# A change to a kernel

A Trainium2 kernel in raw Bass. Each change is traced through the code before it is run; then its result is given, and at the end why.

## The inputs

From the reference program:

~~~python
kernel_name = 'mk_adaln_d2_jaxref_r4_12a803'
~~~

The reference program's inputs, by name, type and shape:

~~~text
L0_attn_x: float32 [4, 1024, 256]
L0_attn_Wq: float32 [256, 256]
L0_attn_bq: float32 [256]
L0_attn_Wk: float32 [256, 256]
L0_attn_bk: float32 [256]
L0_attn_Wv: float32 [256, 256]
L0_attn_bv: float32 [256]
L0_attn_Wo: float32 [256, 256]
L0_attn_bo: float32 [256]
L0_ffn_Wg: float32 [256, 256]
L0_ffn_bg: float32 [256]
L0_ffn_We: float32 [8, 256, 256]
L0_ffn_be: float32 [8, 256]
L0_c: float32 [4, 256]
L0_wmod: float32 [256, 1536]
L1_attn_W_qkv: float32 [256, 3072]
L1_attn_b_qkv: float32 [3072]
L1_attn_W_out: float32 [1024, 256]
L1_attn_b_out: float32 [256]
L1_ffn_ln1_w: float32 [256]
L1_ffn_c_attn_w: float32 [256, 768]
L1_ffn_c_proj_w: float32 [256, 256]
L1_ffn_ln2_w: float32 [256]
L1_ffn_router_w: float32 [256, 8]
L1_ffn_w1: float32 [256, 4096]
L1_ffn_w2: float32 [4096, 256]
L1_c: float32 [4, 256]
L1_wmod: float32 [256, 1536]
~~~

## The kernel

This version passes the check below. Parts that the changes do not touch are left out, as marked.

~~~python
from contextlib import ExitStack
import concourse.bass as bass
from concourse import mybir
F32 = mybir.dt.float32
BF16 = mybir.dt.bfloat16
U32 = mybir.dt.uint32
ALU = mybir.AluOpType
ACT = mybir.ActivationFunctionType
AX = mybir.AxisListType.X
P = 128
B = 4
N = 1024
D = 256
NT = N // P
KC = D // P
EPS = 1e-5
TOPK = 32
E = 8
# ... lines 19 to 21 left out
class Attn:
    def __init__(self, name, slot, head, topk, bias, mask):
        self.name, self.slot, self.topk, self.bias = name, slot, topk, bias
        self.hg = P // slot
# ... lines 26 to 32 stand in the diff
        self.chunk_at = [sum(self.chunks[:u]) for u in range(self.units + 1)]
    def unit(self, u):
        return u // self.hg, u % self.hg
A0 = Attn("a0", 32, 16, True, True, 0)
A1 = Attn("a1", 64, 64, False, True, 1)
A2 = Attn("a2", 32, 16, False, False, 0)
LNS = ["n0", "n1", "n2", "n3", "n4", "n5"]
class Chain:
    def __init__(self, eng, sem):
        self.eng, self.sem, self.n = eng, sem, 0
    def mark(self, ins):
        ins.then_inc(self.sem, 1)
        self.n += 1
        return self.n
    def need(self, n):
        self.eng.wait_ge(self.sem, n)
# ... lines 49 to 52 left out
def build(nc, x, ct, wmod, wqkv, bqk, bv, wo, bo, ffn_wg, ffn_bg, ffn_we, ffn_be, ln_w, router_w, w1, w2, out):
    ctx = ExitStack()
    with ctx:
        def sb(name, shape, dt=F32):
            return ctx.enter_context(nc.sbuf_tensor(name, shape, dt))
        def ps(name, shape, dt=F32):
            return ctx.enter_context(nc.psum_tensor(name, shape, dt))
        def sem(name):
            return ctx.enter_context(nc.semaphore(name))
        mod_dram = nc.dram_tensor("mod_rows", (B, 2, 6, D), F32, kind="Internal").ap()
        pA = [ps(f"pA{i}", [P, N]) for i in range(2)]
        pT = [ps(f"pT{i}", [P, 512]) for i in range(2)]
        pO = ps("pO", [P, N])
# ... lines 66 to 68 left out
        iota8 = sb("iota8", [P, E])
        mhalf = sb("mhalf", [P, NT])
        ctile = sb("ctile", [P, 2, KC, B])
# ... lines 72 to 85 stand in the diff
        bc = sb("bc", [P, 6, D])
        st = sb("st", [P, NT, 6])
# ... lines 88 to 111 stand in the diff
        ixf = sb("ixf", [P, NT, 2])
        gsm = sb("gsm", [P, NT, 8])
        gate = sb("gate", [P, NT, E])
        gate2 = sb("gate2", [P, NT, E])
        gT = sb("gT", [E, N])
        acc = [work[:, 1, i * D:(i + 1) * D] for i in range(4)]
        tmp = [sb(f"tmp{i}", [P, D]) for i in range(2)]
# ... lines 119 to 127 stand in the diff
        s_wld = sem("s_wld")
        s_mld = sem("s_mld")
        s_cexp = sem("s_cexp")
        s_csil = sem("s_csil")
        s_mmm = sem("s_mmm")
        s_mrow = sem("s_mrow")
        s_mst = sem("s_mst")
        s_bld = sem("s_bld")
        s_fmt = sem("s_fmt")
# ... lines 137 to 142 stand in the diff
        for n in LNS:
            ln[n] = {k: sem(f"{n}_{k}") for k in (
                "var",
                "rs",
                "xn",
# ... lines 148 to 155 stand in the diff
                "pj",
                "bs",
                "eqk",
                "ev",
                "s",
# ... lines 161 to 169 stand in the diff
                "be",
# ... lines 171 to 178 stand in the diff
            "se",
            "g",
# ... lines 181 to 187 left out
        m1 = {k: sem(f"m1_{k}") for k in (
# ... lines 189 to 194 left out
            "h",
            "ge",
# ... lines 197 to 202 stand in the diff
        def _(sp):
            sp.dma_start(ctile[:, :, :, :], ct).then_inc(s_mld, 16)
            for l in range(2):
                sp.dma_start(wm_sb[l], wmod[l].rearrange("(k p) n -> p k n", p=P)).then_inc(s_mld, 16)
# ... lines 207 to 214 stand in the diff
                (bo_bc[:, 1, :], bo[1].partition_broadcast(P)),
            ):
                sp.dma_start(dst, src).then_inc(s_wld, 16)
            for l in range(2):
                sp.wait_ge(s_mrow, l + 1)
                sp.dma_start(mod_dram[:, l],
                             modrow.rearrange("b (j d) -> b j d", j=6)).then_inc(s_mst, 16)
# ... lines 222 to 234 stand in the diff
                sp.dma_start(X[:, :, :], x[bass.ds(b, 1)].rearrange("a (t p) d -> p (a t) d", p=P))\
                  .then_inc(s_bld, 16)
# ... lines 237 to 241 left out
                prev = None
                for n, a in enumerate((A0, A1, A2)):
# ... lines 244 to 253 stand in the diff
                    sp.dma_start(w1_sb[par], w1[bass.ds(e, 1)].rearrange("a p k n -> (a p) k n"))\
                      .then_inc(m1["w%d" % par], 16)
# ... lines 256 to 258 left out
                with sp.Fori(0, E // 2 - 1) as ep:
                    it = b * (E // 2) + ep
                    sp.wait_ge(m1["y"], it * 2 * NT)
# ... lines 262 to 266 left out
                sp.wait_ge(s_fin, b + 1)
                sp.dma_start(out[bass.ds(b, 1)].rearrange("a (t p) d -> p (a t) d", p=P), X[:, :, :])\
                  .then_inc(s_out, 16)
            sp.wait_ge(s_out, B * 16)
        @block.gpsimd
        def _(pool):
            c = Chain(pool, s_const)
            c.mark(pool.memset(ident[:, :], 0.0))
# ... lines 275 to 282 stand in the diff
            c.mark(pool.affine_select(out=ident[:, :], in_=ident[:, :], compare_op=ALU.not_equal, fill=1.0,
                                      base=0, pattern=[[-1, P]], channel_multiplier=1))
            c.mark(pool.affine_select(out=identm[:, :], in_=identm[:, :], compare_op=ALU.not_equal, fill=80.0,
                                      base=0, pattern=[[-1, P]], channel_multiplier=1))
# ... lines 287 to 303 stand in the diff
                    half, c = idx // 2, idx % 2
                    act.wait_ge(s["tr"], b * 4 + idx + 1)
# ... lines 306 to 329 stand in the diff
                        act.wait_ge(s["s"], it * U + u + 1)
                        act.wait_ge(s["p"], it * U + max(u - 3, 0))
                        act.activation(ssb[:, u % 4, 0:w], pA[u % 2][:, 0:w], ACT.Copy).then_inc(s["cp"], 1)
                    def exp_topk(u):
                        i, j = a.unit(u)
                        w = (i + 1) * P
                        act.wait_ge(s["mx"], it * a.pairs + u // 2 + 1)
                        act.wait_ge(s["t"], it * CH + a.chunk_at[max(u - 3, 0)])
                        act.activation(pr[:, u % 4, 0:w], ssb[:, u % 4, 0:w], ACT.Exp,
                                       bias=nmax[:, u % 4:u % 4 + 1]).then_inc(s["e"], 1)
                    def exp_plain(u):
                        i, j = a.unit(u)
                        w = (i + 1) * P
                        act.wait_ge(s["s"], it * U + u + 1)
                        act.wait_ge(s["mx"], it * U + u + 1)
                        act.wait_ge(s["t"], it * CH + a.chunk_at[max(u - 3, 0)])
# ... lines 346 to 360 stand in the diff
                        for p in range(a.pairs):
                            for u in (2 * p, 2 * p + 1):
# ... lines 363 to 376 stand in the diff
            with act.Fori(0, B) as b:
# ... lines 378 to 384 left out
                act.wait_ge(f0["nm"], b + 1)
                for t in range(NT):
                    act.activation(lg[:, t, :], lg[:, t, :], ACT.Exp, bias=gsm[:, t, 0:1],
                                   accum_out=gsm[:, t, 1:2]).then_inc(f0["se"], 1)
# ... lines 389 to 406 left out
        def _(pe):
            pe.wait_ge(s_const, N_CONST)
            pe.wait_ge(s_csil, 1)
            for l in range(2):
                if l:
                    pe.wait_ge(s_mrow, 1)
                for c in range(3):
                    for k in range(KC):
# ... lines 415 to 421 stand in the diff
                    half, c = idx // 2, idx % 2
                    if c == 0:
                        pe.wait_ge(s["xn"], b * NT + 4 * half + 4)
                    if idx >= 2:
                        pe.wait_ge(s["ev"], b * 4 + idx - 1)
                    for t in range(4):
# ... lines 428 to 459 stand in the diff
                            pe.wait_ge(done, it * U + u - 1)
# ... lines 461 to 486 stand in the diff
                                sl = slice(j * a.slot, (j + 1) * a.slot)
                                mm = pe.matmul(pO[sl, i * P:i * P + P], vs[:, kb, sl],
                                               prT[:, u % 4, kb * P:kb * P + P],
                                               start=(kb == 0), stop=(kb == i))
                        mm.then_inc(s["pv"], 1)
# ... lines 492 to 516 left out
                    pe.wait_ge(done, it * U + U)
                    for i in range(NT):
                        for j in range(a.hg):
                            sl = slice(j * a.slot, (j + 1) * a.slot)
                            u = i * a.hg + j
                            mm = pe.matmul(pA[0][sl, i * P:i * P + P],
                                           rinv[:, u:u + 1].to_broadcast([P, a.slot]), ident[:, :],
                                           start=True, stop=True)
# ... lines 525 to 531 stand in the diff
                    for g in range(a.groups):
                        mm = pe.matmul(pT[t % 2][:, 0:D], oall[:, g, t * P:t * P + P], wo_sb[:, g, :],
                                       start=(g == 0), stop=(g == a.groups - 1))
                    mm.then_inc(s["y"], 1)
            with pe.Fori(0, B) as b:
# ... lines 537 to 543 left out
                for t in range(NT):
                    if t >= 2:
                        pe.wait_ge(f0["le"], b * NT + t - 1)
                    for k in range(KC):
                        mm = pe.matmul(pT[t % 2][:, 0:D], hT[:, k, t * P:t * P + P], wg[:, k, :],
                                       start=(k == 0), stop=(k == KC - 1))
                    mm.then_inc(f0["lg"], 1)
                pe.wait_ge(f0["g"], b + 1)
                for t in range(NT):
# ... lines 553 to 558 stand in the diff
                    pe.matmul(pT[t % 2][:, 0:D], gT[:, t * P:t * P + P], be[:, :], start=True, stop=True)\
                      .then_inc(f0["yb"], 1)
                    for half in range(2):
                        if t >= 1:
                            pe.wait_ge(f0["yc"], b * 2 * NT + 2 * t + half - 1)
                        for e2 in range(2):
                            e = 4 * half + 2 * e2
                            for k in range(KC):
                                mm = pe.matmul(pA[half][:, e2 * 512:e2 * 512 + 512], hT[:, k, t * P:t * P + P],
# ... lines 568 to 612 left out
        def _(v):
# ... lines 614 to 620 left out
            for l in range(2):
# ... lines 622 to 630 left out
                for j in (2, 5):
# ... lines 632 to 638 left out
                    n = ch.mark(v.scalar_tensor_tensor(out=r, in0=modsgn, scalar=-1.0, in1=modtmp, op0=ALU.add,
                                                       op1=ALU.mult))
# ... lines 641 to 647 stand in the diff
                at0 = ch.n
                for t in range(NT):
                    ch.mark(v.bn_stats(st[:, t, :], src[:, t, :]))
                for t in range(NT):
                    ch.need(at0 + t + 1)
                    k = ch.mark(v.bn_aggr(mv[:, t, :], st[:, t, :]))
                ch.need(k)
                v.tensor_scalar(ve[:, :], mv[:, :, 1], EPS, None, ALU.add).then_inc(s["var"], 1)
                for t in range(NT):
                    if t == 0:
                        v.wait_ge(s["rs"], b + 1)
                    v.tensor_scalar(xn[:, t, :], src[:, t, :], mv[:, t, 0:1], rstd[:, t:t + 1],
                                    ALU.subtract, ALU.mult).then_inc(s["xn"], 1)
            def attention(a, b):
# ... lines 662 to 678 stand in the diff
                        w = (i + 1) * P
                        last = {}
                        for u in us:
# ... lines 682 to 687 stand in the diff
                        for r in range(TOPK // 8 - 1):
                            for u in us:
                                ch.need(last[u])
                                src = ssb[:, u % 4, 0:w] if r == 0 else work[:, u % 2, 0:w]
                                last[u] = ch.mark(v.match_replace(
                                    out=work[:, u % 2, 0:w], in_to_replace=vals[:, u % 4, 8 * r:8 * r + 8],
# ... lines 694 to 710 stand in the diff
                        v.wait_ge(s["e"], it * U + max(u - 3, 0))
                        v.tensor_reduce(nmax[:, u % 4:u % 4 + 1], pA[u % 2][:, 0:w], AX, ALU.max,
# ... lines 713 to 719 stand in the diff
                            v.wait_ge(s["pv"], it * a.pairs + max(u // 2 - 1, 0))
                            v.tensor_copy(prT[:, u % 4, c * 512:c * 512 + w], pT[q % 2][:, 0:w])\
# ... lines 722 to 731 stand in the diff
                            if u + 1 < U:
                                rowmax(u + 1)
                            out_of_psum(u)
                        v.wait_ge(s["e"], it * U + U)
# ... lines 736 to 742 stand in the diff
                s = at[a.name]
# ... lines 744 to 885 left out
def kernel(**inp):
# ... lines 887 to 889 left out
    def slots(w, slot):
        w = np.asarray(w)
        d = w.shape[-1] // 16
        w = w.reshape(w.shape[:-1] + (16, d))
        if d < slot:
            pad = np.zeros(w.shape[:-1] + (slot - d,), w.dtype)
            w = np.concatenate([w, pad], axis=-1)
        return w.reshape(w.shape[:-2] + (16 * slot // P, P))
# ... lines 898 to 903 stand in the diff
    qkv = a["L1_attn_W_qkv"].reshape(D, 3, N)
    bqkv = a["L1_attn_b_qkv"].reshape(3, N)
    cat = a["L1_ffn_c_attn_w"].reshape(D, 3, D)
    arr = {
# ... lines 908 to 919 stand in the diff
        "wo2": out_weights(a["L1_ffn_c_proj_w"], 32),
# ... lines 921 to 941 left out
~~~

## The check

Each version is built for the chip and then run in the instruction-level simulator with its race detector on. The run must end, and the outputs must be finite and agree with the reference within bounds. A version can fail by a data race, a semaphore race, a deadlock, NaN or inf, wrong values, a read of memory that it has not written, or a refusal by the build. The simulator fills memory that was never written with NaN and refuses most reads of bytes that still belong to an earlier tile. The race detector takes semaphore waits and drains, with what follows from them, as order. Queue order serves between TensorE's matmuls and transposes, except in the row-tile case below; on another engine it does not order a compute instruction's write after an earlier compute instruction's read, whatever the distance. It also counts as data races, when nothing orders them, two engines on one PSUM bank and 32-partition quadrant, reads included; two matmuls from different row tiles of one tiling mode into one bank and quadrant; and two Pool instructions in which different Q7 cores both read or both write the same 16 partitions, the cores being counted from each operand's start partition. A wait on an engine's compute instruction covers its earlier compute instructions. Most reads of SBUF or PSUM bytes last written under another tensor's name are refused, padding included.

## Change 1, to the kernel above

~~~diff
--- before.py
+++ after.py
@@ -26,7 +26,7 @@
         self.groups = 16 // self.hg
         self.scale = float(head) ** -0.5
         self.mask = mask
-        self.q_at = 0 if slot == 32 else 4
+        self.narrow = head == 16
         self.units = NT * self.hg
         self.pairs = self.units // 2
         self.chunks = [(i // 4 + 1) for i in range(NT) for _ in range(self.hg)]
@@ -72,14 +72,12 @@
         csig = sb("csig", [P, 2, KC, B])
         wg = sb("wg", [P, KC, D])
         bg_bc = sb("bg_bc", [P, D])
-        we = sb("we", [P, KC, E, D])
         be = sb("be", [E, D])
         lnw = sb("lnw", [P, 2, KC])
         rw = sb("rw", [P, KC, E])
         bo_bc = sb("bo_bc", [P, 2, D])
         X = sb("X", [P, NT, D])
         Z = sb("Z", [P, NT, D])
-        xn = sb("xn", [P, NT, D])
         hT = sb("hT", [P, KC, N])
         fmr = sb("fmr", [P, P])
         fm = sb("fm", [P, 2, 6, KC])
@@ -88,24 +86,41 @@
         mv = sb("mv", [P, NT, 2])
         ve = sb("ve", [P, NT])
         rstd = sb("rstd", [P, NT])
-        wq = sb("wq", [P, KC, 3 * P])
         bqk_sb = sb("bqk_sb", [P, 2])
         bq_s = sb("bq_s", [P, 1])
         bv_bc = sb("bv_bc", [P, P])
+        stack = sb("stack", [P, 2, 16, N], BF16)
+        bqk_n = sb("bqk_n", [P, 2, KC])
+        bq_n = sb("bq_n", [P, KC])
         wo_sb = sb("wo_sb", [P, 8, D])
-        qm = sb("qm", [P, 6, N])
-        kT = sb("kT", [P, N])
+        bv_n = sb("bv_n", [P, 4 * P])
         vs = sb("vs", [P, NT, P])
-        oall = sb("oall", [P, 8, N])
+        oall_n = sb("oall_n", [P, 4, N])
+        vall = oall_n[:, :, :].rearrange("p g (t d) -> p g t d", d=P)
+        first_half = stack[:, 0, :, :].rearrange("p h n -> p (h n)").bitcast(F32)
+        we = first_half[:, 0:4096].rearrange("p (k e n) -> p k e n", k=KC, e=E)
+        qm = first_half[:, 4096:4096 + 2 * N].rearrange("p (j n) -> p j n", j=2)
+        kT = first_half[:, 6144:6144 + N]
+        wq = first_half[:, 7168:7168 + KC * 3 * P].rearrange("p (k n) -> p k n", k=KC)
+        oall_w = stack[:, 1, :, :].rearrange("p h n -> p (h n)").bitcast(F32).rearrange("p (g n) -> p g n", g=8)
         ssb = sb("ssb", [P, 4, N])
         work = sb("work", [P, 2, N])
         pr = sb("pr", [P, 4, N])
         prT = sb("prT", [P, 4, N])
+        keep = sb("keep", [P, 2, N], BF16)
+        junk = sb("junk", [P, N], BF16)
+        thr = sb("thr", [P, 2])
+        ones2 = sb("ones2", [P, 2])
         vals = sb("vals", [P, 4, TOPK])
         nmax = sb("nmax", [P, 4])
         rsum = sb("rsum", [P, 32])
         rinv = sb("rinv", [P, 32])
         rbc = work[:, 0, :]
+        xn = work[:, :, :].rearrange("p a (t d) -> p (a t) d", d=D)
+        wqn = prT[:, :, :].rearrange("p a n -> p (a n)")[:, 0:KC * N].rearrange("p (k n) -> p k n", k=KC)
+        full = ssb
+        part = pr[:, :, :].rearrange("p a n -> p (a n)").bitcast(BF16).rearrange("p (x n) -> p x n", n=N)
+        lowp = work[:, :, :].rearrange("p a n -> p (a n)").bitcast(BF16).rearrange("p (x n) -> p x n", n=N)
         lg = ssb[:, 0:2, :].rearrange("p a (t d) -> p (a t) d", d=D)
         v8 = sb("v8", [P, NT, 8])
         ix8 = sb("ix8", [P, NT, 8], U32)
@@ -119,9 +134,9 @@
         H = [pr[:, 2 * i:2 * i + 2, :].rearrange("p a (f n) -> p (a f) n", n=512) for i in range(2)]
         w1_sb = [ssb[:, i, :].rearrange("p (k f) -> p k f", k=KC) for i in range(2)]
         w2_sb = [ssb[:, 2 + i, :].rearrange("p (k f) -> p k f", k=FC) for i in range(2)]
-        wm_sb = [oall[:, 3 * i:3 * i + 3, :].rearrange("p a n -> p (a n)").rearrange("p (k n) -> p k n", k=KC)
+        wm_sb = [oall_w[:, 3 * i:3 * i + 3, :].rearrange("p a n -> p (a n)").rearrange("p (k n) -> p k n", k=KC)
                  for i in range(2)]
-        modrow = oall[0:B, 6:8, :].rearrange("p a n -> p (a n)")[:, 0:6 * D]
+        modrow = oall_w[0:B, 6:8, :].rearrange("p a n -> p (a n)")[:, 0:6 * D]
         modtmp = ssb[0:B, 0, 0:D]
         modsgn = ssb[0:B, 1, 0:D]
         s_const = sem("s_const")
@@ -137,6 +152,7 @@
         s_fm = sem("s_fm")
         s_fin = sem("s_fin")
         s_out = sem("s_out")
+        s_qz = sem("s_qz")
         dv = sem("dv")
         ac = sem("ac")
         ln = {}
@@ -148,8 +164,12 @@
                 "tr",
                 "ev",
             )}
+        only = {"narrow": ("wn", "pn", "fn", "hn", "rn", "st", "vn", "vw", "vg"), "wide": ("w", "eqk", "ev"),
+                "topk": ("cp", "th", "k", "p", "rs"), "plain": (), "bias": ("bs",)}
         at = {}
         for a in (A0, A1, A2):
+            without = only["wide" if a.narrow else "narrow"] + (() if a.topk else only["topk"])\
+                + (() if a.bias else only["bias"])
             at[a.name] = {k: sem(f"{a.name}_{k}") for k in (
                 "w",
                 "wo",
@@ -161,9 +181,22 @@
                 "cp",
                 "mx",
                 "e",
+                "wn",
+                "pn",
+                "fn",
+                "hn",
+                "rn",
+                "st",
+                "vn",
+                "vw",
+                "vg",
+                "th",
+                "k",
                 "p",
+                "rs",
                 "t",
                 "te",
+                "te2",
                 "pv",
                 "ri",
                 "bc",
@@ -171,8 +204,9 @@
                 "o",
                 "y",
                 "x",
-            )}
+            ) if k not in without}
         f0 = {k: sem(f"f0_{k}") for k in (
+            "w",
             "lg",
             "le",
             "nm",
@@ -197,6 +231,9 @@
             "y",
             "z",
         )}
+        N_WLD = 16 * 9
+        TERMS = ((0, 0), (0, 1), (1, 0), (0, 2), (2, 0), (1, 1))
+        KROWS = 16 * len(TERMS)
         gw_d = {a.name: wqkv[n] for n, a in enumerate((A0, A1, A2))}
         block = ctx.enter_context(nc.Block())
         @block.sync
@@ -207,8 +244,9 @@
             for dst, src in (
                 (wg[:, :, :], ffn_wg.rearrange("(k p) n -> p k n", p=P)),
                 (bg_bc[:, :], ffn_bg.partition_broadcast(P)),
-                (we[:, :, :, :], ffn_we),
                 (be[:, :], ffn_be),
+                (bqk_n[:, :, :], bqk[0]),
+                (bv_n[:, :], bv[0].partition_broadcast(P)),
                 (lnw[:, :, :], ln_w),
                 (rw[:, :, :], router_w.rearrange("(k p) n -> p k n", p=P)),
                 (bo_bc[:, 0, :], bo[0].partition_broadcast(P)),
@@ -222,13 +260,12 @@
             sp.wait_ge(s_mst, 32)
             def group_weights(a, g):
                 s = at[a.name]
-                sp.dma_start(wq[:, :, :], gw_d[a.name][bass.ds(g, 1)].rearrange("a p k n -> (a p) k n"))\
+                sp.dma_start(wq, gw_d[a.name][bass.ds(g, 1)].rearrange("a p k n -> (a p) k n"))\
                   .then_inc(s["w"], 16)
                 if a.bias:
-                    i = 0 if a is A0 else 1
-                    sp.dma_start(bqk_sb[:, :], bqk[i][bass.ds(g, 1)].rearrange("a p n -> (a p) n"))\
+                    sp.dma_start(bqk_sb[:, :], bqk[1][bass.ds(g, 1)].rearrange("a p n -> (a p) n"))\
                       .then_inc(s["w"], 16)
-                    sp.dma_start(bv_bc[:, :], bv[i][bass.ds(g, 1)].partition_broadcast(P)
+                    sp.dma_start(bv_bc[:, :], bv[1][bass.ds(g, 1)].partition_broadcast(P)
                                  .rearrange("p a n -> p (a n)")).then_inc(s["w"], 16)
             with sp.Fori(0, B) as b:
                 sp.wait_ge(s_out, b * 16)
@@ -244,10 +281,27 @@
                     if prev is not None:
                         sp.wait_ge(at[prev.name]["y"], b * NT + NT)
                     sp.dma_start(wo_sb[:, 0:a.groups, :], wo[n]).then_inc(at[a.name]["wo"], 16)
-                    group_weights(a, 0)
-                    with sp.Fori(0, a.groups - 1) as g:
-                        sp.wait_ge(at[a.name]["s"], (b * a.groups + g) * a.units + 1)
-                        group_weights(a, g + 1)
+                    if a.narrow:
+                        s = at[a.name]
+                        sp.dma_start(wqn, wqkv[n]).then_inc(s["wn"], 16)
+                        for c in range(KC):
+                            sp.wait_ge(s["rn"], (b * KC + c + 1) * 4)
+                            sp.wait_ge(s["hn"], (b * KC + c + 1) * 4)
+                            for side in range(2):
+                                for t, term in enumerate(TERMS):
+                                    q = 2 * c + side
+                                    src = lowp[:, q, :] if term[side] == 2 else part[:, 2 * q + term[side], :]
+                                    for hh in range(8):
+                                        sp.dma_start(stack[16 * t:16 * t + 16, side, 8 * c + hh, :],
+                                                     src[16 * hh:16 * hh + 16, :]).then_inc(s["st"], 16)
+                    else:
+                        group_weights(a, 0)
+                        with sp.Fori(0, a.groups - 1) as g:
+                            sp.wait_ge(at[a.name]["s"], (b * a.groups + g) * a.units + 1)
+                            group_weights(a, g + 1)
+                    if a is A0:
+                        sp.wait_ge(at["a0"]["y"], b * NT + NT)
+                        sp.dma_start(we, ffn_we).then_inc(f0["w"], 16)
                     prev = a
                 sp.wait_ge(m1["df"], b + 1)
                 def expert(par, e):
@@ -275,8 +329,8 @@
             c.mark(pool.memset(identm[:, :], 0.0))
             c.mark(pool.memset(tri[:, :, :], 0.0))
             c.mark(pool.memset(mhalf[:, :], -0.5))
-            c.mark(pool.memset(qm[:, :, :], 0.0))
             c.mark(pool.memset(fmr[:, :], 0.0))
+            c.mark(pool.memset(ones2[:, :], 1.0))
             c.mark(pool.iota(iota8[:, :], pattern=[[1, E]], base=0, channel_multiplier=0,
                              allow_small_or_imprecise_dtypes=True))
             c.need(c.n)
@@ -287,17 +341,55 @@
             for m, value in ((0, -(2.0 ** 90)), (1, -125.0)):
                 c.mark(pool.affine_select(out=tri[:, m, :], in_=tri[:, m, :], compare_op=ALU.is_ge, fill=value,
                                           base=0, pattern=[[-1, P]], channel_multiplier=1))
+            def norm(n, b):
+                pool.wait_ge(ln[n]["var"], b + 1)
+                pool.tensor_tensor(rstd[:, :], ve[:, :], mhalf[:, :], ALU.pow).then_inc(ln[n]["rs"], 1)
+            def narrow(a, b):
+                s = at[a.name]
+                U, CH = a.units, a.chunk_at[-1]
+                with pool.Fori(0, a.groups) as g:
+                    it = b * a.groups + g
+                    steps = 1 + (a.pairs if a.topk else 0)
+                    pool.wait_ge(s["vn"], b * 4 + 4)
+                    pool.wait_ge(s["pv"], it * a.pairs)
+                    pool.wait_ge(s["vw"], it * steps)
+                    pool.tensor_tensor(thr[:, :], ones2[:, :], ones2[:, :], ALU.mult).then_inc(s["vw"], 1)
+                    pool.tensor_copy(vs[:, :, :], vall[:, bass.ds(g, 1), :, :].rearrange("p a t d -> p (a t) d")).then_inc(s["vg"], 1)
+                    if a.topk:
+                        def select(p):
+                            us = (2 * p, 2 * p + 1)
+                            w = (a.unit(us[0])[0] + 1) * P
+                            pool.wait_ge(s["th"], it * U + 2 * p + 2)
+                            pool.wait_ge(s["vw"], it * steps + 1 + p)
+                            pool.tensor_tensor(thr[:, :], vals[:, us[0] % 4:us[0] % 4 + 2, TOPK - 1], ones2[:, :],
+                                               ALU.mult).then_inc(s["vw"], 1)
+                            for u in us:
+                                pool.tensor_scalar(keep[:, u % 2, 0:w], ssb[:, u % 4, 0:w],
+                                                   vals[:, u % 4, TOPK - 1:TOPK], None, ALU.is_ge)\
+                                    .then_inc(s["k"], 1)
+                            for u in us:
+                                pool.wait_ge(s["k"], it * U + u + 1)
+                                pool.wait_ge(s["e"], it * U + u + 1)
+                                pool.tensor_tensor(pr[:, u % 4, 0:w], keep[:, u % 2, 0:w], pr[:, u % 4, 0:w],
+                                                   ALU.mult).then_inc(s["p"], 1)
+                        for p in range(a.pairs):
+                            select(p)
             with pool.Fori(0, B) as b:
-                for n in LNS:
-                    pool.wait_ge(ln[n]["var"], b + 1)
-                    pool.tensor_tensor(rstd[:, :], ve[:, :], mhalf[:, :], ALU.pow).then_inc(ln[n]["rs"], 1)
+                norm("n0", b)
+                narrow(A0, b)
+                norm("n1", b)
+                pool.memset(qm, 0.0).then_inc(s_qz, 1)
+                for n in LNS[2:5]:
+                    norm(n, b)
+                narrow(A2, b)
+                norm("n5", b)
         N_CONST = 11
         @block.scalar
         def _(act):
             chain = Chain(act, ac)
             act.wait_ge(s_mld, 48)
             act.activation(csig[:, :, :, :], ctile[:, :, :, :], ACT.Exp, scale=-1.0).then_inc(s_cexp, 1)
-            act.wait_ge(s_wld, 16 * 8)
+            act.wait_ge(s_wld, N_WLD)
             def norm(n, b, scale, shift):
                 s = ln[n]
                 for idx in range(4):
@@ -306,24 +398,47 @@
                     act.activation(hT[:, c, half * 512:half * 512 + 512], pT[idx % 2][:, :], ACT.Identity,
                                    scale=scale[:, c:c + 1],
                                    bias=shift[:, c:c + 1] if shift is not None else 0.0).then_inc(s["ev"], 1)
+            def project_narrow(a, b):
+                s = at[a.name]
+                if a.bias:
+                    act.mul(bq_n[:, :], bqk_n[:, 0, :], a.scale).then_inc(s["bs"], 1)
+                    act.wait_ge(s["bs"], b + 1)
+                for c in range(KC):
+                    for x in range(2):
+                        q = 2 * c + x
+                        act.wait_ge(s["pn"], b * 4 + q + 1)
+                        bias = (bq_n if x == 0 else bqk_n[:, 1, :])[:, c:c + 1] if a.bias else 0.0
+                        act.activation(full[:, q, :], pA[x][:, :], ACT.Identity, scale=a.scale if x == 0 else 1.0,
+                                       bias=bias).then_inc(s["fn"], 1)
+                    for x in range(2):
+                        q = 2 * c + x
+                        act.wait_ge(s["fn"], b * 4 + q + 1)
+                        act.activation(part[:, 4 * c + 2 * x, :], full[:, q, :], ACT.Copy).then_inc(s["hn"], 1)
+                    for x in range(2):
+                        q = 2 * c + x
+                        act.wait_ge(s["rn"], b * 8 + 4 * c + x + 1)
+                        act.activation(part[:, 4 * c + 2 * x + 1, :], full[:, q, :], ACT.Copy).then_inc(s["hn"], 1)
             def attention(a, b):
                 s = at[a.name]
                 U, CH = a.units, a.chunk_at[-1]
                 nw = 48 if a.bias else 16
+                if a.narrow:
+                    project_narrow(a, b)
                 with act.Fori(0, a.groups) as g:
                     it = b * a.groups + g
-                    act.wait_ge(s["w"], it * nw + nw)
-                    if a.bias:
+                    if not a.narrow:
+                        act.wait_ge(s["w"], it * nw + nw)
                         act.mul(bq_s[:, :], bqk_sb[:, 0:1], a.scale).then_inc(s["bs"], 1)
                         act.wait_ge(s["bs"], it + 1)
-                    act.wait_ge(s["pj"], it * 3 + 1)
-                    for j in range(a.hg):
-                        sl = slice(j * a.slot, (j + 1) * a.slot)
-                        act.activation(qm[sl, a.q_at + j, :], pA[0][sl, :], ACT.Identity, scale=a.scale,
-                                       bias=bq_s[sl, :] if a.bias else 0.0).then_inc(s["eqk"], 1)
-                    act.wait_ge(s["pj"], it * 3 + 2)
-                    act.activation(kT[:, :], pA[1][:, :], ACT.Identity,
-                                   bias=bqk_sb[:, 1:2] if a.bias else 0.0).then_inc(s["eqk"], 1)
+                        act.wait_ge(s_qz, b + 1)
+                        act.wait_ge(s["pj"], it * 3 + 1)
+                        for j in range(a.hg):
+                            sl = slice(j * a.slot, (j + 1) * a.slot)
+                            act.activation(qm[sl, j, :], pA[0][sl, :], ACT.Identity, scale=a.scale,
+                                           bias=bq_s[sl, :]).then_inc(s["eqk"], 1)
+                        act.wait_ge(s["pj"], it * 3 + 2)
+                        act.activation(kT, pA[1][:, :], ACT.Identity, bias=bqk_sb[:, 1:2])\
+                           .then_inc(s["eqk"], 1)
                     def copy(u):
                         i, j = a.unit(u)
                         w = (i + 1) * P
@@ -346,15 +461,20 @@
                         act.activation(pr[:, u % 4, 0:w], pA[u % 2][:, 0:w], ACT.Exp,
                                        bias=nmax[:, u % 4:u % 4 + 1],
                                        accum_out=rsum[:, u:u + 1]).then_inc(s["e"], 1)
-                    def out_of_psum(u):
+                    def out_of_psum(u, first):
                         i, j = a.unit(u)
-                        for c in range(a.chunks[u]):
+                        for c in range(first, a.chunks[u]):
                             q = a.chunk_at[u] + c
                             w = min(i + 1 - 4 * c, 4) * P
                             act.wait_ge(s["t"], it * CH + q + 1)
                             act.wait_ge(s["pv"], it * a.pairs + max(u // 2 - 1, 0))
                             act.activation(prT[:, u % 4, c * 512:c * 512 + w], pT[q % 2][:, 0:w], ACT.Copy)\
-                               .then_inc(s["te"], 1)
+                               .then_inc(s["te"] if c == 0 else s["te2"], 1)
+                    def row_sum(u):
+                        w = (a.unit(u)[0] + 1) * P
+                        act.wait_ge(s["p"], it * U + u + 1)
+                        act.activation(junk[:, 0:w], pr[:, u % 4, 0:w], ACT.Copy,
+                                       accum_out=rsum[:, u:u + 1]).then_inc(s["rs"], 1)
                     if a.topk:
                         for u in range(4):
                             copy(u)
@@ -363,14 +483,19 @@
                                 exp_topk(u)
                             if p >= 1:
                                 for u in (2 * p - 2, 2 * p - 1):
-                                    out_of_psum(u)
+                                    row_sum(u)
                                     if u + 4 < U:
                                         copy(u + 4)
+                                    out_of_psum(u, 0)
                         for u in (U - 2, U - 1):
-                            out_of_psum(u)
+                            row_sum(u)
+                            out_of_psum(u, 0)
                     else:
                         for u in range(U):
                             exp_plain(u)
+                            if u >= 1:
+                                out_of_psum(u - 1, 1)
+                        out_of_psum(U - 1, 1)
                     act.wait_ge(s["bc"], it + 1)
                     act.wait_ge(s["o"], it)
                     act.activation(rbc, pA[0][:, :], ACT.Copy).then_inc(s["be"], 1)
@@ -415,7 +540,7 @@
                         mm = pe.matmul(pA[c // 2][0:B, c % 2 * 512:c % 2 * 512 + 512], csig[:, l, k, :],
                                        wm_sb[l][:, k, c * 512:c * 512 + 512], start=(k == 0), stop=(k == KC - 1))
                 mm.then_inc(s_mmm, 1)
-            pe.wait_ge(s_wld, 16 * 8)
+            pe.wait_ge(s_wld, N_WLD)
             def norm(n, b):
                 s = ln[n]
                 for idx in range(4):
@@ -428,32 +553,61 @@
                         mm = pe.transpose(pT[idx % 2][:, t * P:t * P + P],
                                           xn[:, 4 * half + t, c * P:c * P + P], ident[:, :])
                     mm.then_inc(s["tr"], 1)
+            def project_narrow(a, b, n):
+                s = at[a.name]
+                pe.wait_ge(ln[n]["ev"], b * 4 + 4)
+                pe.wait_ge(s["wn"], b * 16 + 16)
+                for c in range(KC):
+                    for x in range(2):
+                        if c:
+                            pe.wait_ge(s["fn"], b * 4 + x + 1)
+                        for h in range(2):
+                            for k in range(KC):
+                                mm = pe.matmul(pA[x][:, h * 512:h * 512 + 512],
+                                               wqn[:, k, x * D + c * P:x * D + c * P + P],
+                                               hT[:, k, h * 512:h * 512 + 512],
+                                               start=(k == 0), stop=(k == KC - 1))
+                        mm.then_inc(s["pn"], 1)
+                pe.wait_ge(s["fn"], b * 4 + 4)
+                for t in range(NT):
+                    if t >= 4:
+                        pe.wait_ge(s["vn"], b * 4 + t // 2 - 1)
+                    for k in range(KC):
+                        mm = pe.matmul(pA[t // 2 % 2][:, t % 2 * 512:t % 2 * 512 + 512], hT[:, k, t * P:t * P + P],
+                                       wqn[:, k, 2 * D:2 * D + 4 * P], start=(k == 0), stop=(k == KC - 1))
+                    mm.then_inc(s["pj"], 1)
             def attention(a, b, n):
                 s = at[a.name]
                 U, CH = a.units, a.chunk_at[-1]
                 nw = 48 if a.bias else 16
                 done = s["cp"] if a.topk else s["e"]
+                if a.narrow:
+                    project_narrow(a, b, n)
                 with pe.Fori(0, a.groups) as g:
-                    pe.wait_ge(ln[n]["ev"], b * 4 + 4)
                     it = b * a.groups + g
-                    pe.wait_ge(s["w"], it * nw + nw)
                     pe.wait_ge(s["be"], it)
                     pe.wait_ge(done, it * U)
-                    for w in range(2):
-                        for h in range(2):
+                    if a.narrow:
+                        pe.wait_ge(s["vn"], b * 4 + 4)
+                        pe.wait_ge(s["st"], (b + 1) * 16 * 16 * KC * len(TERMS))
+                    else:
+                        pe.wait_ge(ln[n]["ev"], b * 4 + 4)
+                        pe.wait_ge(s["w"], it * nw + nw)
+                        for w in range(2):
+                            for h in range(2):
+                                for k in range(KC):
+                                    mm = pe.matmul(pA[w][:, h * 512:h * 512 + 512], wq[:, k, w * P:w * P + P],
+                                                   hT[:, k, h * 512:h * 512 + 512],
+                                                   start=(k == 0), stop=(k == KC - 1))
+                            mm.then_inc(s["pj"], 1)
+                        pe.wait_ge(s["eqk"], it * (a.hg + 1) + a.hg)
+                        for t in range(NT):
                             for k in range(KC):
-                                mm = pe.matmul(pA[w][:, h * 512:h * 512 + 512], wq[:, k, w * P:w * P + P],
-                                               hT[:, k, h * 512:h * 512 + 512],
-                                               start=(k == 0), stop=(k == KC - 1))
+                                mm = pe.matmul(pA[0][:, t * P:t * P + P], hT[:, k, t * P:t * P + P],
+                                               wq[:, k, 2 * P:3 * P], start=(k == 0), stop=(k == KC - 1))
                         mm.then_inc(s["pj"], 1)
-                    pe.wait_ge(s["eqk"], it * (a.hg + 1) + a.hg)
-                    for t in range(NT):
-                        for k in range(KC):
-                            mm = pe.matmul(pA[0][:, t * P:t * P + P], hT[:, k, t * P:t * P + P],
-                                           wq[:, k, 2 * P:3 * P], start=(k == 0), stop=(k == KC - 1))
-                    mm.then_inc(s["pj"], 1)
-                    pe.wait_ge(s["eqk"], it * (a.hg + 1) + a.hg + 1)
-                    pe.wait_ge(s["ev"], it + 1)
+                        pe.wait_ge(s["eqk"], it * (a.hg + 1) + a.hg + 1)
+                        pe.wait_ge(s["ev"], it + 1)
                     def scores(u):
                         i, j = a.unit(u)
                         if u >= 2:
@@ -461,26 +615,48 @@
                         w = (i + 1) * P
                         for lo in range(0, w, 512):
                             hi = min(lo + 512, w)
-                            mm = pe.matmul(pA[u % 2][:, lo:hi], qm[:, a.q_at + j, i * P:i * P + P], kT[:, lo:hi],
-                                           start=True, stop=(hi < w))
+                            if a.narrow:
+                                h = g * a.hg + j
+                                q = stack[0:KROWS, 0, bass.ds(h, 1), i * P:i * P + P].rearrange("p a n -> p (a n)")
+                                k = stack[0:KROWS, 1, bass.ds(h, 1), lo:hi].rearrange("p a n -> p (a n)")
+                            else:
+                                q, k = qm[:, j, i * P:i * P + P], kT[:, lo:hi]
+                            mm = pe.matmul(pA[u % 2][:, lo:hi], q, k, start=True, stop=(hi < w))
                         mm = pe.matmul(pA[u % 2][:, w - P:w], identm[:, :], tri[:, a.mask, :],
                                        start=False, stop=True)
                         mm.then_inc(s["s"], 1)
+                    U2 = a.hg * NT // 2
+                    def second(u):
+                        return max(u - (U - U2), 0)
+                    def free(q):
+                        if q < 0:
+                            pe.wait_ge(s["te"], it * U)
+                            pe.wait_ge(s["te2"], it * U2)
+                            return
+                        u = next(u for u in range(U) if a.chunk_at[u + 1] > q)
+                        if q == a.chunk_at[u]:
+                            pe.wait_ge(s["te"], it * U + u + 1)
+                        else:
+                            pe.wait_ge(s["te2"], it * U2 + second(u + 1))
                     def turn(u):
                         i, j = a.unit(u)
                         pe.wait_ge(s["p"] if a.topk else s["e"], it * U + u + 1)
                         for c in range(a.chunks[u]):
                             q = a.chunk_at[u] + c
-                            pe.wait_ge(s["te"], it * CH + max(q - 1, 0))
+                            free(q - 2)
                             for kb in range(4 * c, min(4 * c + 4, i + 1)):
                                 mm = pe.transpose(pT[q % 2][:, kb % 4 * P:kb % 4 * P + P],
                                                   pr[:, u % 4, kb * P:kb * P + P], ident[:, :])
                             mm.then_inc(s["t"], 1)
                     def values(p):
                         i, j = a.unit(2 * p)
-                        pe.wait_ge(s["te"], it * CH + a.chunk_at[2 * p + 2])
+                        pe.wait_ge(s["te"], it * U + 2 * p + 2)
+                        if second(2 * p + 2):
+                            pe.wait_ge(s["te2"], it * U2 + second(2 * p + 2))
                         if p == 0:
                             pe.wait_ge(s["o"], it)
+                            if a.narrow:
+                                pe.wait_ge(s["vg"], it + 1)
                         for kb in range(i + 1):
                             for u in (2 * p, 2 * p + 1):
                                 j = a.unit(u)[1]
@@ -525,7 +701,9 @@
                     mm.then_inc(s["bc"], 1)
                 pe.wait_ge(s["o"], b * a.groups + a.groups)
                 pe.wait_ge(s["wo"], b * 16 + 16)
-                pe.wait_ge(s["te"], (b * a.groups + a.groups) * CH)
+                pe.wait_ge(s["te"], (b * a.groups + a.groups) * U)
+                pe.wait_ge(s["te2"], (b * a.groups + a.groups) * (U // 2))
+                oall = oall_n if a.narrow else oall_w
                 for t in range(NT):
                     if t >= 2:
                         pe.wait_ge(s["x"], b * NT + t - 1)
@@ -553,6 +731,7 @@
                     mm = pe.transpose(pT[t // 4][0:E, t % 4 * P:t % 4 * P + P], gate[:, t, :], ident[:, :])
                 mm.then_inc(f0["gt"], 1)
                 pe.wait_ge(f0["ge"], b * 2 + 2)
+                pe.wait_ge(f0["w"], b * 16 + 16)
                 for t in range(NT):
                     if t >= 2:
                         pe.wait_ge(f0["x"], b * NT + t - 1)
@@ -641,7 +820,7 @@
                     ch.need(n)
                 v.sem_inc(s_mrow, 1)
             ch.restart()
-            v.wait_ge(s_wld, 16 * 8)
+            v.wait_ge(s_wld, N_WLD)
             v.wait_ge(s_const, N_CONST)
             def norm(n, b, src):
                 s = ln[n]
@@ -662,17 +841,37 @@
                 s = at[a.name]
                 U, CH = a.units, a.chunk_at[-1]
                 nw = 48 if a.bias else 16
+                if a.narrow:
+                    for c in range(KC):
+                        for x in range(2):
+                            q = 2 * c + x
+                            v.wait_ge(s["hn"], b * 8 + 4 * c + x + 1)
+                            v.tensor_tensor(full[:, q, :], full[:, q, :], part[:, 4 * c + 2 * x, :], ALU.subtract)\
+                             .then_inc(s["rn"], 1)
+                        for x in range(2):
+                            q = 2 * c + x
+                            v.wait_ge(s["hn"], b * 8 + 4 * c + x + 3)
+                            v.tensor_tensor(lowp[:, q, :], full[:, q, :], part[:, 4 * c + 2 * x + 1, :],
+                                            ALU.subtract).then_inc(s["rn"], 1)
+                    for t2 in range(4):
+                        v.wait_ge(s["pj"], b * NT + 2 * t2 + 2)
+                        psv = pA[t2 % 2][:, :].rearrange("p (t g d) -> p g t d", t=2, d=P)
+                        if a.bias:
+                            v.tensor_tensor(vall[:, :, 2 * t2:2 * t2 + 2, :], psv,
+                                            bv_n[:, :].rearrange("p (g d) -> p g d", d=P).unsqueeze(2)
+                                            .to_broadcast([P, 4, 2, P]), ALU.add)\
+                             .then_inc(s["vn"], 1)
+                        else:
+                            v.tensor_copy(vall[:, :, 2 * t2:2 * t2 + 2, :], psv).then_inc(s["vn"], 1)
                 ch.restart()
                 with v.Fori(0, a.groups) as g:
                     it = b * a.groups + g
-                    v.wait_ge(s["w"], it * nw + nw)
-                    v.wait_ge(s["pj"], it * 3 + 3)
-                    psv = pA[0][:, :].rearrange("p (t n) -> p t n", n=P)
-                    if a.bias:
+                    if not a.narrow:
+                        v.wait_ge(s["w"], it * nw + nw)
+                        v.wait_ge(s["pj"], it * 3 + 3)
+                        psv = pA[0][:, :].rearrange("p (t n) -> p t n", n=P)
                         v.tensor_tensor(vs[:, :, :], psv, bv_bc[:, :].unsqueeze(1).to_broadcast([P, NT, P]),
                                         ALU.add).then_inc(s["ev"], 1)
-                    else:
-                        v.tensor_copy(vs[:, :, :], psv).then_inc(s["ev"], 1)
                     def select(p):
                         us = (2 * p, 2 * p + 1)
                         i = a.unit(us[0])[0]
@@ -682,6 +881,10 @@
                             last[u] = ch.mark(v.max(vals[:, u % 4, 0:8], ssb[:, u % 4, 0:w]))
                         ch.need(last[us[1]])
                         v.wait_ge(s["e"], it * U + max(us[0] - 2, 0))
+                        if us[1] + 2 < U:
+                            v.wait_ge(s["cp"], it * U + us[1] + 3)
+                        if us[0] >= 2:
+                            v.wait_ge(s["k"], it * U + us[0])
                         c = us[0] % 4
                         v.tensor_scalar(nmax[:, c:c + 2], vals[:, c:c + 2, 0], -1.0, None, ALU.mult)\
                          .then_inc(s["mx"], 1)
@@ -694,17 +897,11 @@
                                     in_values=src, imm_value=NEG_REPLACED))
                             for u in us:
                                 ch.need(last[u])
-                                last[u] = ch.mark(v.max(vals[:, u % 4, 8 * r + 8:8 * r + 16],
-                                                        work[:, u % 2, 0:w]))
-                        for u in us:
-                            ch.need(last[u])
-                            v.wait_ge(s["e"], it * U + u + 1)
-                            if u % 2 and u + 2 < U:
-                                v.wait_ge(s["cp"], it * U + u + 3)
-                            v.scalar_tensor_tensor(out=pr[:, u % 4, 0:w], in0=ssb[:, u % 4, 0:w],
-                                                   scalar=vals[:, u % 4, TOPK - 1:TOPK],
-                                                   in1=pr[:, u % 4, 0:w], op0=ALU.is_ge, op1=ALU.mult,
-                                                   accum_out=rsum[:, u:u + 1]).then_inc(s["p"], 1)
+                                m = v.max(vals[:, u % 4, 8 * r + 8:8 * r + 16], work[:, u % 2, 0:w])
+                                if r < TOPK // 8 - 2:
+                                    last[u] = ch.mark(m)
+                                else:
+                                    m.then_inc(s["th"], 1)
                     def rowmax(u):
                         w = (a.unit(u)[0] + 1) * P
                         v.wait_ge(s["s"], it * U + u + 1)
@@ -713,7 +910,7 @@
                                         negate=True).then_inc(s["mx"], 1)
                     def out_of_psum(u):
                         i, j = a.unit(u)
-                        for c in range(a.chunks[u]):
+                        for c in range(1):
                             q = a.chunk_at[u] + c
                             w = min(i + 1 - 4 * c, 4) * P
                             v.wait_ge(s["t"], it * CH + q + 1)
@@ -722,10 +919,10 @@
                              .then_inc(s["te"], 1)
                     if a.topk:
                         v.wait_ge(s["cp"], it * U + 2)
-                        v.memset(rsum[:, :], 0.0)
+                        v.memset(rinv[:, :], 0.0)
                         for p in range(a.pairs):
                             select(p)
-                        v.wait_ge(s["p"], it * U + U)
+                        v.wait_ge(s["rs"], it * U + U)
                     else:
                         rowmax(0)
                         for u in range(U):
@@ -736,7 +933,7 @@
                     v.reciprocal(rinv[:, 0:U], rsum[:, 0:U]).then_inc(s["ri"], 1)
                     v.wait_ge(s["pv"], it * a.pairs + a.pairs)
                     v.wait_ge(s["be"], it + 1)
-                    v.tensor_tensor(oall[:, bass.ds(g, 1), :].rearrange("p a n -> p (a n)"), pO[:, :], rbc,
+                    v.tensor_tensor((oall_n if a.narrow else oall_w)[:, bass.ds(g, 1), :].rearrange("p a n -> p (a n)"), pO[:, :], rbc,
                                     ALU.mult).then_inc(s["o"], 1)
                     ch.restart()
             def project(a, b, dst, bias, gate_row):
@@ -898,6 +1095,9 @@
     def group(wq, wk, wv, slot):
         ws = [slots(w, slot).reshape(KC, P, -1, P).transpose(2, 1, 0, 3) for w in (wq, wk, wv)]
         return np.ascontiguousarray(np.concatenate(ws, axis=3))
+    def narrow(wq, wk, wv):
+        w = np.concatenate([wq, wk, slots(wv, 32).reshape(D, 4 * P)], axis=1)
+        return np.ascontiguousarray(w.reshape(KC, P, N).transpose(1, 0, 2))
     def out_weights(w, slot):
         return np.ascontiguousarray(slots(np.asarray(w).T, slot).transpose(2, 1, 0))
     a = {k: np.asarray(v) for k, v in inp.items()}
@@ -908,12 +1108,12 @@
         "x": a["L0_attn_x"],
         "ct": np.ascontiguousarray(np.stack([a["L0_c"], a["L1_c"]]).reshape(2, B, KC, P).transpose(3, 0, 2, 1)),
         "wmod0": a["L0_wmod"], "wmod1": a["L1_wmod"],
-        "wqkv0": group(a["L0_attn_Wq"].T, a["L0_attn_Wk"].T, a["L0_attn_Wv"].T, 32),
+        "wqkv0": narrow(a["L0_attn_Wq"].T, a["L0_attn_Wk"].T, a["L0_attn_Wv"].T),
         "wqkv1": group(qkv[:, 0], qkv[:, 1], qkv[:, 2], 64),
-        "wqkv2": group(cat[:, 0], cat[:, 1], cat[:, 2], 32),
-        "bqk0": np.ascontiguousarray(np.stack([slots(a["L0_attn_bq"], 32), slots(a["L0_attn_bk"], 32)], axis=2)),
+        "wqkv2": narrow(cat[:, 0], cat[:, 1], cat[:, 2]),
+        "bqk0": np.ascontiguousarray(np.stack([a["L0_attn_bq"], a["L0_attn_bk"]]).reshape(2, KC, P).transpose(2, 0, 1)),
         "bqk1": np.ascontiguousarray(np.stack([slots(bqkv[0], 64), slots(bqkv[1], 64)], axis=2)),
-        "bv0": np.ascontiguousarray(slots(a["L0_attn_bv"], 32)),
+        "bv0": np.ascontiguousarray(slots(a["L0_attn_bv"], 32).reshape(4 * P)),
         "bv1": np.ascontiguousarray(slots(bqkv[2], 64)),
         "wo0": out_weights(a["L0_attn_Wo"].T, 32),
         "wo1": out_weights(a["L1_attn_W_out"], 64),
~~~

### Trace

1. The diff in its order.
   - `Attn`: `q_at` goes, `narrow = head == 16` comes (A0, A2).
   - Buffers: `we`, `qm`, `kT`, `wq` become views of `stack` half 0, and `oall_w` is half 1. `xn` and `lowp` are views of `work`, `wqn` of `prT`, `full` of `ssb`, `part` of `pr`, `vall` of `oall_n`. New tiles: `keep`, `junk`, `thr`, `ones2`, `bqk_n`, `bq_n`, `bv_n`.
   - Semaphores: a per-attention set through `only`, plus `s_qz`, `f0["w"]`, `te2`.
   - Sync: new loads, 192 stack DMAs per c, and `we` loaded after A0.
   - Pool: `narrow`, `select`, the `qm` memset.
   - ACT: `project_narrow`, `row_sum`, split evacuation.
   - PE: `project_narrow`, bf16 scores with K=96, `free`, `values`.
   - DVE: splits, `vall`, `select` without its last operation, `out_of_psum` for chunk 0.
   - Host: `narrow` packing.

2. Constants. Does `N_WLD = 16 * 9` match? The loads are wg, bg, be, bqk_n, bv_n, lnw, rw and two bo: nine. `N_CONST` loses the `qm` memset and gains `ones2`, so it stays 11.

3. View sizes. `first_half` is 16·1024 bf16, or 8192 fp32. `we` takes 0–4095, `qm` 4096–6143, `kT` 6144–7167, `wq` 7168–7935: it fits without overlap. `part` has 8 rows and its top index is 4+2+1=7; `lowp` has 4. SBUF: about 87 KiB leaves and 88 KiB comes. The growth is small and the total is partly left out.

4. Who fills the stack? ACT writes `part[4c+2x]` and `part[4c+2x+1]`; sync reads `2*q + term` with q=2c+side, the same index. `rn` and `hn` each rise by 4 per c, and sync waits for `(b * KC + c + 1) * 4`, so all parts are ready. PE waits `st` ≥ (b+1)·3072, and 2·2·6·8 DMAs × 16 = 3072. Rows 0–95 are all written, and `KROWS` is 96. Every term sees all of head h's 16 rows.

5. Split order. `rn` runs sub0, sub1, low0, low1, and ACT's second copy waits b·8+4c+x+1. DVE's low step waits `hn` at 4c+x+3, the second copy, which itself followed `rn`; the DVE write of `full` is thereby ordered before its reread. The terms kept leave an error near fp32 size.

6. Overwrites of aliased storage. `lowp` lands in `work` after PE's transposes of `xn`, since `hn` follows `pn`, which follows `ln[n]["ev"]`. Is `work` rewritten while sync still reads it? DVE's `match_replace` follows `cp`, which follows `s`, which follows PE's `st` wait. `pr` is likewise safe at exp. `wqn` in `prT` is read last by the V projection; `prT` is rewritten after `t`, later on PE.

7. `vall` and `oall_n`. Pool copies `vall` group g into `vs`; DVE overwrites `oall_n` group g after `pv`, which PE issues after `vg`. That write is ordered. `vs` is rewritten after `pv` ≥ it·pairs. PSUM reuse in the V projection: t=4 waits `vn` 1, t=6 waits `vn` 2, matching the two pA tiles.

8. `qm` is cleared by Pool after n1's `var`, which follows A0's output on DVE, so PE's score reads of `stack` are over. ACT waits `s_qz` ≥ b+1. `we` occupies other columns and PE waits `f0["w"]`.

9. `te`/`te2`. A0 has U=32, so U2=16 units have a second chunk. `free(q-2)` picks the count of the chunk that last held bank q%2; for unit 16, first chunk q=16, it asks `te` ≥ 15 for chunk 14. The mapping holds, and `values` waits both counts.

10. DVE `select`. The final `v.max` now increments `th` and is not in the chain. Is `work[:, u % 2]` rewritten too early by the next pair's `match_replace`? At pair p DVE waits `k` ≥ it·U+2p; Pool's `k` for the earlier pair follows `th`. The wait closes it, for the last pair too.

11. Pool `select`, buffer `keep[:, u % 2]`. The first loop writes it at `k`, the second reads it at `p`. Pair p+1 writes the same two slots. Does anything order that write after the earlier read? Pool's own waits before it are `th` ≥ it·32+2p+2 and `vw` ≥ it·17+1+p. The `vw` value is reached by the `thr` instruction of the previous pair, which precedes that pair's `p` instructions. Pool never waits on `p`. So the order has to come through DVE's `th`.

12. First trips. At pair 1 DVE has us=(2,3) and waits `cp` ≥ 6, so copy(5). In ACT's trip p=1, copy(5) comes after `row_sum(1)`, which waits `p` ≥ 2: pair 0's reads are done. Middle trip, pair 8: `cp` ≥ 20, copy(19) follows `row_sum(15)`, which waits `p` ≥ 16: pair 7 is done. Pair 14: `cp` ≥ 32, copy(31) follows `row_sum(27)`, `p` ≥ 28: pair 13 is done.

13. Last trip, pair 15, us=(30,31). `if us[1] + 2 < U` is 33 < 32, so the `cp` wait is skipped. The waits left are `e` ≥ it·32+28 and `k` ≥ it·32+30. `k` 30 is keep(29), which Pool issues before p(28) and p(29). `e` 28 is exp(27), whose `t` wait covers chunks only before unit 24. The wait carried over from pair 14 reaches `p` 28, units up to 27. Thus `th` 32 can be met without p(28) having finished.

14. Does another path serve? `vw` 16 in the group is `thr` of pair 14, too early. The `k` and `e` waits sit before p(28) and p(29) and do not report their completion. Hence keep(30), writing `keep[:, 0]`, is not ordered after p(28), reading `keep[:, 0]`; keep(31) and p(29) are the same on slot 1. Queue order on Pool does not order a write after an earlier read under the check. The Trainium skill's GPSIMD page also says consecutive Pool instructions are no barrier between cores, though these operands lie on each core's own partitions. The gap recurs in each A0 group.

15. Remaining places. A2 has no topk and never touches `keep`. ACT's `row_sum` waits `p` before reading `pr`; exp's rewrite of `pr` is covered by `t`. `rsum` is read after `rs` ≥ it·U+U.

16. Weighing: values, counts and initial writes line up, and no cycle of waits shows. The one fault found is the missing order at A0's last pair, an unordered write after read on `keep`. It depends on no data and is met in the first group of the first batch, so the forecast is a data race. The remaining doubt is whether the detector counts this pair on Pool.

Verdict before the run: it fails with a data race (chance of passing: 30 in 100).

### Result

The version deadlocked.

~~~text
DeadlockException: Deadlock detected!
simulate(): machine quiescent with 5 timeline(s) still parked — deadlock:
  Core 0: ACT waits for DVE, DVE waits for ACT.
  The program has branches, so an instruction said to be still to come may never run.
  Core 0: ACT is stuck at I-1109 (EventSemaphore, just before kernel.py:453): a0_mx (Sem151) is 1 and must be >= 2. DVE I-5548 (TensorScalarPtr, kernel.py:889) adds 1 on each pass of its loop, and DVE is stuck in that loop at I-5580; 15 more instructions would add to it.
  Core 0: DVE is stuck at I-5580 (EventSemaphore, just before kernel.py:889): a0_cp (Sem150) is 4 and must be >= 6. ACT I-1078 (Activation, kernel.py:447) adds 1 on each pass of its loop, and ACT is stuck in that loop at I-1109; 31 more instructions would add to it.
  Core 0: SP is stuck at I-330 (DMACopy, kernel.py:304): a0_y (Sem174) is 0 and must be >= 8. PE I-3419 (Matmult, kernel.py:711) would add 1, but comes 507 instructions after I-7649, where PE is stuck; 7 more instructions would add to it.
  Core 0: PL is stuck at I-704 (RegisterAlu, just before kernel.py:364): a0_th (Sem162) is 2 and must be >= 4. DVE I-5570 (Max, kernel.py:900) adds 1 on each pass of its loop, and DVE is stuck in that loop at I-5580; 31 more instructions would add to it.
  Core 0: PE is stuck at I-7649 (FusedRegOps, just before kernel.py:624): a0_cp (Sem150) is 4 and must be >= 5. ACT I-1078 (Activation, kernel.py:447) adds 1 on each pass of its loop, and ACT is stuck in that loop at I-1109; 31 more instructions would add to it.
~~~

## Trying a fix

ACT has `a0_mx` 1 and needs 2; DVE has `a0_cp` 4 and needs 6. In `select(1)`, us=(2,3), DVE waits for 3+3=6 copies before raising `mx` to 2. ACT copied units 0–3 and stands at `exp_topk(2)`, which needs that `mx`; `copy(4)` and `copy(5)` follow it. The change moved the `cp` wait ahead of `mx`. The wait protects the next pair's `v.max` reads, so it belongs at the end of `select`, after `th`. There it no longer orders the preceding pair's `keep` reads before Pool's overwrite, the hazard of steps 11–14, now at every later pair. Pool must wait for `p` itself. Successive `row_sum` calls likewise reuse `junk` without a wait; `rs` orders those writes.

~~~diff
--- before.py
+++ after.py
@@ -361,4 +361,5 @@
                             w = (a.unit(us[0])[0] + 1) * P
                             pool.wait_ge(s["th"], it * U + 2 * p + 2)
+                            pool.wait_ge(s["p"], it * U + 2 * p)
                             pool.wait_ge(s["vw"], it * steps + 1 + p)
                             pool.tensor_tensor(thr[:, :], vals[:, us[0] % 4:us[0] % 4 + 2, TOPK - 1], ones2[:, :],
@@ -474,4 +475,5 @@
                         w = (a.unit(u)[0] + 1) * P
                         act.wait_ge(s["p"], it * U + u + 1)
+                        act.wait_ge(s["rs"], it * U + u)
                         act.activation(junk[:, 0:w], pr[:, u % 4, 0:w], ACT.Copy,
                                        accum_out=rsum[:, u:u + 1]).then_inc(s["rs"], 1)
@@ -882,6 +884,4 @@
                         ch.need(last[us[1]])
                         v.wait_ge(s["e"], it * U + max(us[0] - 2, 0))
-                        if us[1] + 2 < U:
-                            v.wait_ge(s["cp"], it * U + us[1] + 3)
                         if us[0] >= 2:
                             v.wait_ge(s["k"], it * U + us[0])
@@ -903,4 +903,6 @@
                                 else:
                                     m.then_inc(s["th"], 1)
+                        if us[1] + 2 < U:
+                            v.wait_ge(s["cp"], it * U + us[1] + 3)
                     def rowmax(u):
                         w = (a.unit(u)[0] + 1) * P
~~~

`mx` 2 now needs no later copy, so `exp_topk(2)` can start and `copy(5)` can follow. The end wait still precedes the next pair's reads and orders `row_sum(u - 4)` before `exp_topk(u)` through `copy(u)`. The added `p` and `rs` waits count earlier work on their own engine, so they close no cycle. The left-out PE order and later attentions, never reached by the failed run, remain the main risk. Chance of passing: 64 in 100.

The patched version passed the check.

The run confirms that the build ends and passes; the patched version was not run on a chip. The patch cures the cycle. Pool now also finishes one pair's products before the next `keep` writes, and each `row_sum` waits for the one before. No run tested those two waits alone, and `junk` is never read in the printed lines. Placing the `cp` wait directly after the `mx` increment would break this cycle too, but no run tried that place, and whether it is free of other cycles also rests on the left-out PE order.

## Why change 1 failed

The deciding rule comes from the code: two in-order queues each wait on what the other issues later, so neither moves. Before the change the same threshold stood in the removed closing loop, after `mx` and the `e` wait, so ACT's later copies could meet it. A chip would hang too; the Trainium skill's page on debugging hangs lists unsatisfiable semaphore waits as a cause.

The trace in hindsight. Step 12 failed. It used "At pair 1 DVE has us=(2,3) and waits `cp` ≥ 6, so copy(5)" as proof of order and assumed that the wait could be met. It placed copy(5) in ACT's trip p=1 without reading the start of that trip, where `exp_topk` waits on `mx`. Its pair 8 and pair 14 examples repeat the error.

Step 16's "no cycle of waits shows" is therefore false; no step compared the moved `cp` wait with its old place. Step 1's "192 stack DMAs per c" is also false: each c issues 2·6·8 = 96, and 192 is the count for both, as step 4 uses it. The fault does not rest on this. Step 15's "exp's rewrite of `pr` is covered by `t`" holds for PE's reads, but not for every access. `t` does not report ACT's own `row_sum` read of `pr`, which `exp_topk` must follow through `copy`, `cp` and `mx`.

The missing order on `keep` in steps 13 and 14 recounts correctly for the waits of the failing version, but no run reached that pair. The patched version closes it with `pool.wait_ge(s["p"], it * U + 2 * p)`.

To carry over. When a wait moves ahead of an increment on the same engine, follow the instruction that meets the wait back through its own queue, and check that it does not sit behind a wait on that increment, directly or through other engines.
